# A change to a kernel

A Trainium2 kernel in raw Bass. Each change is traced through the code before it is run; then its result is given, and at the end why.

## The inputs

From the reference program:

~~~python
kernel_name = 'mk_decoder_postln_d2_seqx_r8_0e399c'
~~~

The reference program's inputs, by name, type and shape:

~~~text
x: float32 [4, 256, 128]
ctx_1024: float32 [4, 64, 128]
fside_BxSxS2_0: float32 [4, 256, 64]
mask_BxSxS2_ff0: float32 [4, 256, 64]
L0_attn_Wq: float32 [128, 128]
L0_attn_bq: float32 [128]
L0_attn_Wk: float32 [128, 128]
L0_attn_bk: float32 [128]
L0_attn_Wv: float32 [128, 128]
L0_attn_bv: float32 [128]
L0_attn_Wo: float32 [128, 128]
L0_attn_bo: float32 [128]
L0_attn_et_gate: float32 [1, 1, 1]
L0_attn_is_gate: float32 [1, 1, 1]
L0_attn_time_bias: float32 [1, 1, 500]
L0_xattn_Wq: float32 [128, 128]
L0_xattn_bq: float32 [128]
L0_xattn_Wk: float32 [128, 128]
L0_xattn_bk: float32 [128]
L0_xattn_Wv: float32 [128, 128]
L0_xattn_bv: float32 [128]
L0_xattn_Wo: float32 [128, 128]
L0_xattn_bo: float32 [128]
L0_ffn_router_w: float32 [8, 128]
L0_ffn_w1: float32 [8, 256, 128]
L0_ffn_w2: float32 [8, 128, 256]
L1_attn_Wq: float32 [128, 256]
L1_attn_Wk: float32 [128, 256]
L1_attn_Wv: float32 [128, 128]
L1_attn_Wo: float32 [128, 128]
L1_attn_lambda_q1: float32 [8]
L1_attn_lambda_k1: float32 [8]
L1_attn_lambda_q2: float32 [8]
L1_attn_lambda_k2: float32 [8]
L1_attn_gamma: float32 [128]
L1_attn_beta: float32 [128]
L1_xattn_Wq: float32 [128, 128]
L1_xattn_Wk: float32 [128, 128]
L1_xattn_Wv: float32 [128, 128]
L1_xattn_gate: float32 [1, 16, 1, 1]
L1_xattn_ln_g: float32 [128]
L1_xattn_ln_b: float32 [128]
L1_xattn_Wp: float32 [128, 128]
L1_xattn_bp: float32 [128]
L1_ffn_sg_w: float32 [256, 128]
L1_ffn_su_w: float32 [256, 128]
L1_ffn_sd_w: float32 [128, 256]
L1_ffn_router_w: float32 [8, 128]
L1_ffn_routing_bias: float32 [8]
L1_ffn_wg: float32 [8, 256, 128]
L1_ffn_wu: float32 [8, 256, 128]
L1_ffn_wd: float32 [8, 128, 256]
~~~

## The kernel

This version passes the check below. Parts that the changes do not touch are left out, as marked.

~~~python
from contextlib import ExitStack
import concourse.bass as bass
from concourse import mybir
F32 = mybir.dt.float32
BF16 = mybir.dt.bfloat16
U32 = mybir.dt.uint32
ACT = mybir.ActivationFunctionType
ALU = mybir.AluOpType
AX = mybir.AxisListType
P = 128
B, T, D = 4, 256, 128
TC = 64
H, HD = 16, 8
QT = T // P
E, HID = 8, 256
HH = HID // P
STRIP = 32
G4 = P // STRIP
NPROD = 6
KPART = (0, 0, 1, 0, 2, 1)
QPART = (0, 1, 0, 2, 0, 1)
SROWS = NPROD * HD
# ... lines 23 to 29 stand in the diff
TOP = -1.0
KINDS = ("a0", "x0", "f0", "d1", "x1", "f1")
UNITS = [(kind, b) for kind in KINDS for b in range(B)]
HEADS = {"a0": H, "x0": H, "d1": 2 * H, "x1": H}
KEYS = {"a0": T, "x0": TC, "d1": T, "x1": TC + T}
ATT = [u for u, (k, _) in enumerate(UNITS) if k[0] != "f"]
ORDER_A = {u: n for n, u in enumerate(ATT)}
# ... lines 37 to 42 left out
def b_items(kind, g):
    s0 = G4 * g
    if kind == "x0":
        return [("c", s0), ("c", s0 + 2)]
    if kind == "x1":
        return [("c", s0), ("c", s0 + 2)] + [("s", s0 + j) for j in range(G4)]
    return [("s", s0 + j) for j in range(G4)]
def groups(kind):
    return HEADS[kind] // G4
# ... lines 52 to 134 stand in the diff
    items = len(a_items(UNITS[u][0]))
    return items * n // m, items * (n + 1) // m
class Banks:
    def __init__(self, ctx, nc):
        self.full = [ctx.enter_context(nc.semaphore(f"bank{i}_full")) for i in range(8)]
        self.free = [ctx.enter_context(nc.semaphore(f"bank{i}_free")) for i in range(8)]
        self.uses = [0] * 8
        self.place = {}
        self.turn = {}
    def take(self, pe, key, pool):
        t = self.turn.get(pool, 0)
        self.turn[pool] = t + 1
        i = pool[t % len(pool)]
        n = self.uses[i]
        self.uses[i] = n + 1
        self.place[key] = (i, n)
        if n:
            pe.wait_ge(self.free[i], n)
        return i
    def await_full(self, eng, key):
        i, n = self.place[key]
        eng.wait_ge(self.full[i], n + 1)
        return i
    def await_read(self, eng, key):
        i, n = self.place[key]
        eng.wait_ge(self.free[i], n + 1)
POOL_A, POOL_B, POOL_O, POOL_M = (0, 1), (2, 3), (4, 5), (6, 7)
def decoder(nc, I, out):
    with ExitStack() as ctx:
        def sb(name, shape, dt=F32):
            return ctx.enter_context(nc.sbuf_tensor(name, shape, dt))
        def sem(name):
            return ctx.enter_context(nc.semaphore(name))
        banks = Banks(ctx, nc)
        PS = ctx.enter_context(nc.psum_tensor("PS", [P, 8, 512], F32))
# ... lines 170 to 178 left out
        W = {}
# ... lines 180 to 189 left out
        cols = {n: sb("c_" + n, [P, 1]) for n in ("a0_q", "a0_k", "x0_q", "x0_k")}
# ... lines 191 to 206 left out
        fst = PR[0:TC, 10:12, :].rearrange("p x (b t) -> p (x b) t", t=T)
        hid = [sb(f"hid{i}", [P, 3 * QT * T // 2]) for i in range(2)]
        bias_np, bias_tp = (h[:, :].bitcast(BF16).rearrange("p (c t) -> p c t", c=3) for h in hid)
        sig = sb("sig", [P, 3 * B * QT * TC // 2])
        fsp = sig[:, :].bitcast(BF16).rearrange("p (b c t) -> p b c t", b=B, c=3)
        fstp = sb("fstp", [TC, B, 3, T], BF16)
        xT = sb("xT", [P, B, T])
# ... lines 214 to 220 stand in the diff
        qp = sb("qp", [P, 3, 2 * T], BF16)
        kp = sb("kp", [P, 3, 2 * T], BF16)
        QS = sb("QS", [P, 2, 2 * H, T], BF16)
        KS = sb("KS", [P, 2, 2 * H * T], BF16)
        VX = sb("VX", [P, 2, 3, H, STRIP])
        v0 = sb("v0", [P, B, D])
        mx = sb("mx", [P, 2, 2 * H])
        mf = sb("mf", [2 * H, T])
        mr = sb("mr", [2 * H, T])
        mp = sb("mp", [2 * H, 3, T], BF16)
        OR = sb("OR", [P, 8, T])
        on = sb("on", [P, QT, D])
# ... lines 233 to 238 left out
        st = sb("st", [P, 6])
# ... lines 240 to 250 left out
        in_first = sem("in_first")
        in_a0 = sem("in_a0")
        in_cross = sem("in_cross")
        in_rest = sem("in_rest")
        late_in = sem("late_in")
        ext_done = sem("ext_done")
        win_in = sem("win_in")
        consts = sem("consts")
        zeroed = sem("zeroed")
        cleared = sem("cleared")
        ones_in = sem("ones_in")
        bias_sum = sem("bias_sum")
        setup_v = sem("setup_v")
        lam_sums = sem("lam_sums")
        act_set = sem("act_set")
# ... lines 266 to 279 stand in the diff
        mix_out = sem("mix_out")
        mix_in = sem("mix_in")
        var_ready = sem("var_ready")
        rstd_ready = sem("rstd_ready")
        rt_in = sem("rt_in")
        rt_exp = sem("rt_exp")
        stored = sem("stored")
        ks_view = [KS[:, par, :] for par in range(2)]
        def kstack(u):
            kind, _ = UNITS[u]
            n = KEYS[kind]
            return ks_view[ORDER_A[u] % 2][:, 0:HEADS[kind] * n].rearrange("p (s t) -> p s t", t=n)
        AU = ORDER_A
# ... lines 293 to 302 left out
        def p_count(u, g):
            return pbanks_before[u] + sum(len(b_items(UNITS[u][0], x)) for x in range(g + 1))
        f_units = [u for u, (k, _) in enumerate(UNITS) if k[0] == "f"]
        e_before, n = {}, 0
        for u in f_units:
            e_before[u] = n
            n += EXPERTS[UNITS[u][0]]
# ... lines 310 to 321 stand in the diff
        def prev(u, k=1):
            return ATT[AU[u] - k] if AU[u] >= k else None
        def sent_dmas(u):
            return sum(3 * (HEADS[UNITS[v][0]] // H) for v in ATT if v <= u)
        def last_t(u):
            return ("t", u, QT - 1, groups(UNITS[u][0]) // 4 - 1)
        block = ctx.enter_context(nc.Block())
# ... lines 329 to 351 left out
        N_FIRST, N_A0, N_CROSS, N_REST = (16 * len(x) for x in (load_first, load_a0, load_cross, load_rest))
        late = [(wg[:, 0:E, :], I["wg"].rearrange("e h i -> h e i")), (wg[:, E, :], I["sg"]),
                (wu[:, 0:E, :], I["wu"].rearrange("e h i -> h e i")), (wu[:, E, :], I["su"])]
        @block.tensor
        def _(pe):
            def mm(o, l, r, start, stop):
                return pe.matmul(o, l, r, start=start, stop=stop, skip_group_check=True)
            pe.wait_ge(in_first, N_FIRST)
            pe.wait_ge(consts, 1)
            def setup_bias():
# ... lines 362 to 365 left out
                last.then_inc(banks.full[i], 1)
# ... lines 367 to 371 left out
                last.then_inc(banks.full[i], 1)
            def setup_cross():
# ... lines 374 to 377 left out
                last.then_inc(banks.full[i], 1)
                pe.wait_ge(bias_sum, 1)
                for h in range(2):
# ... lines 381 to 384 left out
                                                fs[:, 2 * h + b2, qt, :], ident[:, :])
                    last.then_inc(banks.full[i], 1)
            def tokens(u):
                kind, b = UNITS[u]
                if kind != "a0":
                    pe.wait_ge(x_new, X_COUNT[u - B])
                i = banks.take(pe, ("xt", u), POOL_M)
# ... lines 392 to 419 stand in the diff
                x = xT[:, b, :]
                if u == 0:
                    pe.wait_ge(in_a0, N_A0)
                i = banks.take(pe, ("v", u), POOL_M)
                w = W[kind + "_v"][:, :]
                if kind != "x0":
                    for qt in range(QT):
# ... lines 427 to 429 left out
                if kind == "x1":
                    mm(PS[0:TC - 1, i, 2 * D:3 * D], ctxT[:, b, 1:TC], w, True, True)
                    last = mm(PS[:, i, 3 * D:4 * D], ctx0[:, b, :], w, True, True)
                last.then_inc(banks.full[i], 1)
            def amax(u, lo, hi):
                kind, b = UNITS[u]
                items = a_items(kind)
# ... lines 437 to 444 stand in the diff
                    i = banks.take(pe, ("a", u, it), POOL_A)
                    if kind == "x1":
                        last = mm(PS[:, i, 0:TC + T - 1], q[:, s, qt1 * P:(qt1 + 1) * P], k[:, s, 1:TC + T], True, True)
                    elif kind == "x0":
                        for p in range(3):
                            r = fsp[:, b, p, :].unsqueeze(1).to_broadcast([P, G4, QT * TC])
                            mm(PS[:, i, :], identb[:, :], r, p == 0, False)
# ... lines 452 to 463 left out
                    last.then_inc(banks.full[i], 1)
            def mneg(u):
                n = HEADS[UNITS[u][0]]
                banks.await_read(pe, ("a", u, len(a_items(UNITS[u][0])) - 1))
                i = banks.take(pe, ("m", u), POOL_M)
                for qt in range(QT):
                    last = pe.transpose(PS[0:n, i, qt * P:(qt + 1) * P], mx[:, qt, 0:n], ident[:, :])
                last.then_inc(banks.full[i], 1)
            def bexp(u, g, n):
                kind, b = UNITS[u]
                if g == 0 and n == 0:
                    pe.wait_ge(m_in, 16 * MROWS * (AU[u] + 1))
# ... lines 476 to 496 left out
                last.then_inc(banks.full[i], 1)
            def pv(u, g):
                kind, b = UNITS[u]
                for n in range(len(b_items(kind, g))):
                    banks.await_read(pe, ("b", u, g, n))
# ... lines 502 to 521 left out
            def post(u, k):
# ... lines 523 to 532 left out
                last.then_inc(banks.full[i], 1)
            def ont(u):
# ... lines 535 to 537 left out
                else:
                    pe.wait_ge(on_ready, AU[u] + 1)
                src = cm if kind == "a0" else on
# ... lines 541 to 543 left out
                last.then_inc(banks.full[i], 1)
            def wo(u):
                kind, b = UNITS[u]
                banks.await_read(pe, ("ont", u))
# ... lines 548 to 550 left out
                last.then_inc(banks.full[i], 1)
            def route(u):
                kind, b = UNITS[u]
                tokens(u)
                banks.await_read(pe, ("xt", u))
                x = xT[:, b, :]
                if kind == "f0":
                    pe.wait_ge(in_rest, N_REST)
# ... lines 559 to 561 left out
                last.then_inc(banks.full[i], 1)
            def up(u, e):
                kind, b = UNITS[u]
                x = xT[:, b, :]
                if kind == "f1":
                    pe.wait_ge(late_in, 16 * len(late))
                for j, (name, w) in enumerate([("h", w1)] if kind == "f0" else [("g", wg), ("u", wu)]):
# ... lines 569 to 571 left out
                    last.then_inc(banks.full[i], 1)
            def down(u, e):
# ... lines 574 to 576 left out
                banks.await_read(pe, ("h" if kind == "f0" else "u", u, e))
# ... lines 578 to 582 left out
                                  t == 0, t == HH - 1)
                last.then_inc(banks.full[i], 1)
            for step, u, a in order():
                if step == "setup_bias":
                    setup_bias()
                elif step == "setup_cross":
# ... lines 589 to 596 stand in the diff
                    lo, hi = part_of(u, a)
                    amax(u, lo, hi)
                elif step == "mneg":
                    mneg(u)
                elif step == "bexp":
                    bexp(u, *a)
# ... lines 603 to 619 left out
        def _(act):
            act.wait_ge(in_first, N_FIRST)
            act.activation(lam[:, 4:5], gates[:, 0:1], ACT.Exp, scale=-1.0).then_inc(act_set, 1)
            def setup_rest():
                act.wait_ge(in_rest, N_REST)
# ... lines 625 to 627 left out
            def bexp(u, g, n):
                kind, b = UNITS[u]
                if n == 0 and groups_before[u] + g >= 2:
                    u2, g2 = (u, g - 2) if g >= 2 else (prev(u), groups(UNITS[prev(u)][0]) + g - 2)
                    banks.await_full(act, ("o", u2, g2))
                what, s = b_items(kind, g)[n]
                i = banks.await_full(act, ("b", u, g, n))
                pr = P if what == "s" else TC - (kind == "x1")
                act.activation(PR[0:pr, p_slot(u, g, n), :], PS[0:pr, i, :], ACT.Exp).then_inc(banks.free[i], 1)
            def pv(u, g):
                if g == 0 and prev(u) is not None:
                    banks.await_full(act, last_t(prev(u)))
                i = banks.await_full(act, ("o", u, g))
                act.copy(OR[:, g, :], PS[:, i, 0:T]).then_inc(banks.free[i], 1)
            def ont(u):
                i = banks.await_full(act, ("ont", u))
                act.copy(OT[:, :, :], PS[:, i, 0:QT * P].rearrange("p (q t) -> p q t", t=P)).then_inc(banks.free[i], 1)
            def route(u):
# ... lines 646 to 651 left out
            def ffn(u, e):
                kind, b = UNITS[u]
                ne = e_before[u] + e
                if kind == "f0":
                    i = banks.await_full(act, ("h", u, e))
                    if ne >= 2:
                        banks.await_full(act, ("y",) + flat_e[ne - 2])
                    act.activation(hs[ne % 2], PS[:, i, :], ACT.Gelu).then_inc(banks.free[i], 1)
                else:
                    i = banks.await_full(act, ("g", u, e))
# ... lines 662 to 679 stand in the diff
                    act.copy(xT[:, UNITS[u][1], :], PS[:, i, 0:T]).then_inc(banks.free[i], 1)
                if step == "route":
                    route(u)
                if step == "bexp":
                    bexp(u, *a)
                elif step == "pv":
# ... lines 686 to 691 left out
        def _(pool):
            nlink = [0]
            def link(ins):
                nlink[0] += 1
                ins.then_inc(p_chain, 1)
                pool.wait_ge(p_chain, nlink[0])
# ... lines 698 to 700 left out
            link(pool.memset(flip[:, :], 0.0))
            link(pool.affine_select(out=flip[:, :], in_=flip[:, :], compare_op=ALU.not_equal, fill=1.0,
                                    base=1 - P, pattern=[[1, P]], channel_multiplier=1))
            link(pool.tensor_copy(identb[:, :], ident[:, :]))
            link(pool.iota(iota8[:, :], pattern=[[1, E]], base=0, channel_multiplier=0,
                           allow_small_or_imprecise_dtypes=True))
# ... lines 707 to 723 stand in the diff
                pool.wait_ge(var_ready, npow[0])
# ... lines 725 to 733 stand in the diff
                    power()
        @block.sync
        def _(sp):
            for dst, src in load_first:
                sp.dma_start(dst, src).then_inc(in_first, 16)
            off = T - 1 - TB // 2
# ... lines 740 to 744 left out
            end = 2 * T - off - TB
            sp.dma_start(bass.AP(tensor=ext, offset=off + TB, ap=[[1, end], [1, 1]]),
                         bass.AP(tensor=tb, offset=TB - 1, ap=[[0, end], [1, 1]])).then_inc(ext_done, 16)
            sp.wait_ge(ext_done, 48)
            for qt in range(QT):
                sp.dma_start(win[:, qt, :], bass.AP(tensor=ext, offset=P - P * qt, ap=[[1, P], [1, T]])).then_inc(win_in, 16)
# ... lines 751 to 762 stand in the diff
                        sp.dma_start(d[p, row:row + P, col:col + tn], parts_sb[:, p, t0:t0 + tn]).then_inc(out_sem, 16)
            def stack(u, par, out_sem, dst, which, in_sem, n, c0):
                d = scr[2 * par + which]
                sp.wait_ge(out_sem, 16 * sent_dmas(u))
                for j, p in enumerate((QPART, KPART)[which]):
                    src = d[p, 0:n * HD, 0:c0].rearrange("(s d) t -> d s t", d=HD)
                    sp.dma_start(dst[j * HD:(j + 1) * HD], src).then_inc(in_sem, 16)
            for step, u, a in order():
# ... lines 771 to 795 stand in the diff
                        sp.dma_start(bass.AP(tensor=mix, offset=(b * T + qt * P) * HD, ap=[[HD, P], [B * T * HD, H], [1, HD]]),
                                     on[:, qt, :].rearrange("p (h d) -> p h d", d=HD)).then_inc(mix_out, 16)
                elif step == "ont" and kind == "a0":
                    sp.wait_ge(mix_out, 16 * QT * B)
                    if u:
                        banks.await_full(sp, ("ont", u - 1))
                    sp.dma_start(cm[:, :, :], bass.AP(tensor=mix, offset=u * T * D, ap=[[D, P], [P * D, QT], [1, D]])).then_inc(mix_in, 16)
                elif step == "ffn_end" and (kind == "f1" or b == B - 1):
                    sp.wait_ge(x_new, X_COUNT[u])
                    if kind == "f1":
                        sp.dma_start(out[b].rearrange("(t p) d -> p t d", p=P), X[:, b, :, :]).then_inc(stored, 16)
                    else:
                        for dst, src in late:
                            sp.dma_start(dst, src).then_inc(late_in, 16)
            sp.wait_ge(stored, 16 * B)
        @block.vector
        def _(dve):
            nlink = [0]
            def link(ins):
                nlink[0] += 1
                ins.then_inc(v_chain, 1)
                dve.wait_ge(v_chain, nlink[0])
            def parts(src, dst, tmp_, last=None):
                link(dve.tensor_copy(dst[0], src))
                link(dve.tensor_tensor(tmp_, src, dst[0], ALU.subtract))
                link(dve.tensor_copy(dst[1], tmp_))
                ins = dve.tensor_tensor(dst[2], tmp_, dst[1], ALU.subtract)
                if last is None:
                    link(ins)
                else:
                    ins.then_inc(last, 1)
            side = [iter(())]
# ... lines 828 to 836 stand in the diff
                for key, raw, p3 in (("bn", bias_n, bias_np), ("bt", bias_t, bias_tp)):
                    i = banks.await_full(dve, key)
# ... lines 839 to 844 stand in the diff
                i = banks.await_full(dve, "ctxT")
                dve.tensor_copy(ctxT[:, :, :], PS[:, i, 0:B * TC].rearrange("p (b t) -> p b t", t=TC)).then_inc(banks.free[i], 1)
                banks.await_read(dve, "ctxT")
                link(dve.tensor_copy(ctx0[:, :, :], ctxT[:, :, 0:1].to_broadcast([P, B, P])))
                dve.tensor_tensor(fs[:, :, :, :], fs[:, :, :, :], fm[:, :, :, :], ALU.add).then_inc(bias_sum, 1)
                dve.wait_ge(bias_sum, 1)
                for h in range(2):
                    i = banks.await_full(dve, ("ft", h))
                    dve.tensor_copy(fst[:, 2 * h:2 * h + 2, :], PS[0:TC, i, :].rearrange("p (b t) -> p b t", t=T)).then_inc(banks.free[i], 1)
                banks.await_read(dve, ("ft", 1))
# ... lines 855 to 859 left out
                dve.wait_ge(setup_v, 2)
            def setup_rest():
                dve.wait_ge(in_rest, N_REST)
                link(dve.tensor_tensor(lam4[:, 0, :], lam4[:, 0, :], lam4[:, 1, :], ALU.mult))
                link(dve.tensor_tensor(lam4[:, 2, :], lam4[:, 2, :], lam4[:, 3, :], ALU.mult))
                dve.tensor_reduce(lam[:, 0:2], lam4[:, 0:4:2, :], AX.X, ALU.add).then_inc(lam_sums, 1)
# ... lines 866 to 884 stand in the diff
                i = banks.await_full(dve, ("v", u))
                if n >= 2:
                    u2 = prev(u, 2)
                    banks.await_full(dve, ("o", u2, groups(UNITS[u2][0]) - 1))
                def to_vx(rows_, kt, c):
                    o = VX[0:rows_, par, kt, :, 0:HD]
                    src = PS[0:rows_, i, c * D:(c + 1) * D].rearrange("p (h d) -> p h d", d=HD)
# ... lines 892 to 900 left out
                if kind == "x1":
                    to_vx(TC - 1, 2, 2)
                    last = dve.tensor_tensor(v0[:, b, :].rearrange("p (h d) -> p h d", d=HD),
                                             PS[:, i, 3 * D:4 * D].rearrange("p (h d) -> p h d", d=HD),
                                             gate_t[:, :].unsqueeze(2).to_broadcast([P, H, HD]), ALU.mult)
                last.then_inc(banks.free[i], 1)
            def amax(u, lo, hi):
                kind, b = UNITS[u]
                items = a_items(kind)
                if lo == 0 and hi and AU[u]:
                    banks.await_full(dve, ("m", prev(u)))
                for it in range(lo, hi):
                    s, qt = items[it]
                    i = banks.await_full(dve, ("a", u, it))
                    if kind == "x1":
                        o, src = mx[:, qt, s:s + 1], PS[:, i, 0:TC + T - 1]
                    elif kind == "x0":
                        o = mx[:, :, G4 * s:G4 * s + G4].rearrange("p q s -> p s q")
                        src = PS[:, i, :].rearrange("p (s q t) -> p s q t", q=QT, t=TC)
                    else:
                        o, src = mx[:, :, s], PS[:, i, :].rearrange("p (q t) -> p q t", t=T)
                    dve.tensor_reduce(o, src, AX.X, ALU.max).then_inc(banks.free[i], 1)
                    for _ in range(2):
                        next(side[0], None)
            def mneg(u):
                n = HEADS[UNITS[u][0]]
                i = banks.await_full(dve, ("m", u))
                if AU[u]:
                    dve.wait_ge(m_in, 16 * MROWS * AU[u])
                dve.tensor_scalar(mf[0:n, :], PS[0:n, i, 0:T], -1.0, TOP, ALU.mult, ALU.add).then_inc(banks.free[i], 1)
                banks.await_read(dve, ("m", u))
                parts(mf[0:n, :], [mp[0:n, p, :] for p in range(3)], mr[0:n, :], mp_ready)
                dve.wait_ge(mp_ready, AU[u] + 1)
# ... lines 934 to 940 left out
            def norm(src, dst, gain=None, offset=None, done=None, add=None):
# ... lines 942 to 950 left out
                for qt in range(QT):
                    ins = dve.tensor_scalar(dst[qt], src[qt], mv[:, qt, 0:1], rstd[:, qt:qt + 1], ALU.subtract, ALU.mult)
                    if gain is not None:
                        yield from hold(ins)
                        yield from hold(dve.tensor_tensor(dst[qt], dst[qt], gain, ALU.mult))
                        ins = dve.tensor_tensor(dst[qt], dst[qt], offset, ALU.add)
# ... lines 957 to 960 left out
            def post(u, k):
# ... lines 962 to 1017 left out
            def route(u):
# ... lines 1019 to 1025 left out
                else:
                    dve.tensor_tensor(lg[:, :, :], ps, rbias[:, :].unsqueeze(1).to_broadcast([P, QT, E]),
                                      ALU.add).then_inc(rt_in, 1)
                    dve.wait_ge(rt_in, nf + 1)
                    dve.sem_inc(banks.free[i], 1)
# ... lines 1031 to 1037 left out
                if kind == "f0":
                    dve.tensor_tensor(gt[:, :, 0], top[:, :, 0], top[:, :, 1], ALU.subtract).then_inc(rt_in, 1)
# ... lines 1040 to 1051 left out
            def add_expert(u, e):
                kind, b = UNITS[u]
                i = banks.await_full(dve, ("y", u, e))
                for qt in range(QT):
# ... lines 1056 to 1058 left out
                    elif e < E:
                        ins = dve.scalar_tensor_tensor(out=a_, in0=ps, scalar=gate[:, b, qt, e:e + 1], in1=a_,
                                                       op0=ALU.mult, op1=ALU.add)
                    else:
                        ins = dve.tensor_tensor(a_, ps, a_, ALU.add)
                ins.then_inc(banks.free[i], 1)
                banks.await_read(dve, ("y", u, e))
            def ffn(u, e):
                if UNITS[u][0] == "f1":
                    ne = e_before[u] + e
                    i = banks.await_full(dve, ("u", u, e))
                    banks.await_read(dve, ("g", u, e))
                    banks.await_full(dve, ("y",) + flat_e[ne - 2])
                    dve.tensor_tensor(hs[ne % 2], PS[:, i, :], sg[ne % 2], ALU.mult).then_inc(banks.free[i], 1)
                if e:
                    add_expert(u, e - 1)
            def ffn_end(u):
                kind, b = UNITS[u]
                add_expert(u, EXPERTS[kind] - 1)
                link(dve.tensor_tensor(y[:, :, :], acc[:, :, :], X[:, b, :, :], ALU.add))
                for _ in norm([y[:, qt, :] for qt in range(QT)], [X[:, b, qt, :] for qt in range(QT)], done=x_new):
                    pass
                dve.wait_ge(x_new, X_COUNT[u])
            for step, u, a in order():
# ... lines 1083 to 1089 stand in the diff
                elif step == "setup_cross":
# ... lines 1091 to 1098 stand in the diff
                    amax(u, *part_of(u, a))
                elif step == "mneg":
                    mneg(u)
                elif step == "post":
                    side[0] = post(u, a)
                elif step == "wo":
# ... lines 1105 to 1111 left out
def kernel(**inputs):
# ... lines 1113 to 1139 left out
    arrays, I = {}, {}
    for name, v in a.items():
        v = np.ascontiguousarray(v)
        arrays["in_" + name] = v
        I[name] = nc.dram_tensor("in_" + name, v.shape, mybir.dt.from_np(v.dtype), kind="ExternalInput").ap()
# ... lines 1145 to 1148 left out
~~~

## The check

Each version is built for the chip and then run in the instruction-level simulator with its race detector on. The run must end, and the outputs must be finite and agree with the reference within bounds. A version can fail by a data race, a semaphore race, a deadlock, NaN or inf, wrong values, a read of memory that it has not written, or a refusal by the build. The simulator fills memory that was never written with NaN and refuses most reads of bytes that still belong to an earlier tile.

## Change 1, to the kernel above

~~~diff
--- before.py
+++ after.py
@@ -23,7 +23,6 @@
 MROWS = 3
 SCALE = float(HD) ** -0.5
 EXPERTS = {"f0": E, "f1": E + 1}
-AFTER = 8
 LAMBDA_INIT = 0.8 - 0.6 * 2.718281828459045 ** (-0.3 * 11)
 EPS = 1e-5
 TB = 500
@@ -52,83 +51,82 @@
 def turned(u):
     return QT * groups(UNITS[u][0]) // 4
 AT_ONT, AT_WO, AT_XT, AT_PREP = 5, 6, 7, 8
-FIRST_EXPERTS, AT_EXPERTS = 20, 8
+A_FROM, A_TO = 1 / 8, 7 / 8
+def expert_steps(u):
+    return [("route", u, 0)] + [("ffn", u, e) for e in range(EXPERTS[UNITS[u][0]])] + [("ffn_end", u, 0)]
+def start(u):
+    return [("xt", u, 0), ("qprep", u, 0), ("kprep", u, 0), ("stacks", u, 0), ("vprep", u, 0)]
 def order():
-    def expert_steps(u):
-        return [("route", u, 0)] + [("ffn", u, e) for e in range(EXPERTS[UNITS[u][0]])] + [("ffn_end", u, 0)]
-    def chain(us):
-        queue = []
-        now = [0]
-        def due(until=None):
-            while queue and (queue[0][0] <= now[0] or until is not None):
-                step = queue.pop(0)[1]
-                yield step
-                if step[:2] == ("ffn_end", until):
-                    return
-        yield "xt", us[0], 0
-        yield "prep", us[0], 0
-        if UNITS[us[0]][0] == "a0":
-            yield "setup_bias", 0, 0
-        yield "amax", us[0], (0, 1)
-        yield "mneg", us[0], 0
-        yield "vprep", us[0], 0
-        yield "xt", us[1], 0
-        yield "prep", us[1], 0
-        yield "vprep", us[1], 0
-        for n, u in enumerate(us):
-            kind = UNITS[u][0]
-            G = groups(kind)
-            more, mixed = n + 1 < len(us), kind == "a0"
-            items = [(g, i) for g in range(G) for i in range(len(b_items(kind, g)))]
-            N = len(items)
-            also = {}
-            if n:
-                for k in range(turned(us[n - 1])):
-                    also.setdefault(1 + k, []).append(("post", us[n - 1], k))
-                if not mixed:
-                    also.setdefault(AT_ONT * N // 16, []).append(("ont", us[n - 1], 0))
-                    also.setdefault(AT_WO * N // 16, []).append(("wo", us[n - 1], 0))
-            if n + 2 < len(us):
-                also.setdefault(AT_XT * N // 16, []).append(("xt", us[n + 2], 0))
-                also.setdefault(AT_PREP * N // 16, []).append(("prep", us[n + 2], 0))
-            if mixed and n == 2:
-                also.setdefault(N // 2, []).append(("setup_cross", 0, 0))
-            late = N // AFTER
-            for k, (g, i) in enumerate(items):
-                yield "bexp", u, (g, i)
-                if more and k >= late:
-                    yield "amax", us[n + 1], (k - late, N - late)
-                if i == 1 and g:
-                    yield "pv", u, g - 1
-                for step in also.get(k, ()):
-                    if step[0] == "xt" and UNITS[step[1]][0] == "d1":
-                        yield from due(step[1] - B)
-                    yield step
-                    if step[0] == "wo" and UNITS[step[1]][0] in ("x0", "x1"):
-                        steps = expert_steps(step[1] + B)
-                        queue += [(n + 1 if j < FIRST_EXPERTS else n + 1 + AT_EXPERTS / 16, st)
-                                  for j, st in enumerate(steps)]
-                now[0] = n + (k + 1) / (N + 1)
-                yield from due()
-            if more:
+    first = [u for u in ATT if UNITS[u][0] == "a0"]
+    rest = [u for u in ATT if UNITS[u][0] != "a0"]
+    yield from start(0)[:4]
+    yield "setup_bias", 0, 0
+    yield from start(1)[:4]
+    yield "amax", 0, (0, 1)
+    yield "mneg", 0, 0
+    yield "vprep", 0, 0
+    yield "vprep", 1, 0
+    yield from chain(first)
+    v0, v1 = rest[:2]
+    yield "kprep", v1, 0
+    for k in range(turned(first[-1])):
+        yield "post", first[-1], k
+    for n, u in enumerate(first):
+        yield "ont", u, 0
+        yield "wo", u, 0
+        if n < 2:
+            yield "xt", rest[n], 0
+            yield "qprep", rest[n], 0
+            yield "stacks", rest[n], 0
+    yield "vprep", v0, 0
+    yield "vprep", v1, 0
+    yield "amax", v0, (0, 1)
+    yield "mneg", v0, 0
+    yield from chain(rest)
+    for k in range(turned(rest[-1])):
+        yield "post", rest[-1], k
+    yield "ont", rest[-1], 0
+    yield "wo", rest[-1], 0
+    for step in expert_steps(rest[-1] + B):
+        yield step
+def chain(us):
+    for n, u in enumerate(us):
+        kind = UNITS[u][0]
+        G = groups(kind)
+        more, mixed = n + 1 < len(us), kind == "a0"
+        items = [(g, i) for g in range(G) for i in range(len(b_items(kind, g)))]
+        N = len(items)
+        also = {}
+        if n:
+            for k in range(turned(us[n - 1])):
+                also.setdefault(1 + k, []).append(("post", us[n - 1], k))
+            if not mixed:
+                also.setdefault(AT_ONT * N // 16, []).append(("ont", us[n - 1], 0))
+                also.setdefault(AT_WO * N // 16, []).append(("wo", us[n - 1], 0))
+        if n + 2 < len(us):
+            for step, at in (("xt", AT_XT), ("qprep", AT_PREP), ("kprep", AT_PREP)):
+                also.setdefault(at * N // 16, []).append((step, us[n + 2], 0))
+        if mixed and n == 2:
+            also.setdefault(N // 2, []).append(("setup_cross", 0, 0))
+        if mixed and n == 3:
+            also.setdefault(N // 2, []).append(("kprep", B, 0))
+        lo, hi = int(N * A_FROM), int(N * A_TO)
+        for k, (g, i) in enumerate(items):
+            yield "bexp", u, (g, i)
+            if more and lo <= k < hi:
+                yield "amax", us[n + 1], (k - lo, hi - lo)
+            if i == 1 and g:
+                yield "pv", u, g - 1
+            yield from also.get(k, ())
+            if more and k == min(hi, N - 1):
                 yield "mneg", us[n + 1], 0
-            now[0] = n + 1
-            yield from due()
-            yield "pv", u, G - 1
-            if n + 2 < len(us):
-                yield "vprep", us[n + 2], 0
-        for k in range(turned(us[-1])):
-            yield "post", us[-1], k
-            now[0] += 1 / 16
-            yield from due()
-        for u in us if UNITS[us[0]][0] == "a0" else us[-1:]:
-            yield "ont", u, 0
-            yield "wo", u, 0
-        if UNITS[us[-1]][0] == "x1":
-            yield from due(us[-1] + B - 1)
-            yield from expert_steps(us[-1] + B)
-    for kinds in (("a0",), ("x0", "d1", "x1")):
-        yield from chain([u for u, (k, _) in enumerate(UNITS) if k in kinds])
+        yield "pv", u, G - 1
+        if n + 2 < len(us):
+            yield "stacks", us[n + 2], 0
+        if n and UNITS[us[n - 1]][0] in ("x0", "x1"):
+            yield from expert_steps(us[n - 1] + B)
+        if n + 2 < len(us):
+            yield "vprep", us[n + 2], 0
 X_COUNT = {u: n + 1 for n, u in enumerate(u for step, u, _ in order() if step in ("wo", "ffn_end"))}
 def part_of(u, part):
     n, m = part
@@ -214,7 +212,6 @@
         ctx0 = sb("ctx0", [P, B, P])
         qf = sb("qf", [P, 2 * T])
         kf = sb("kf", [P, 2 * T])
-        rf = sb("rf", [P, 2 * T])
         vf = sb("vf", [P, 2 * T])
         hs = [h[:, 0:HH * T] for h in hid]
         sg = [sig[:, 0:HH * T], vf[:, :]]
@@ -266,14 +263,13 @@
         v_chain = sem("v_chain")
         p_chain = sem("p_chain")
         x_new = sem("x_new")
-        q_ready = sem("q_ready")
         k_ready = sem("k_ready")
         qp_ready = sem("qp_ready")
         kp_ready = sem("kp_ready")
         qp_out = sem("qp_out")
         kp_out = sem("kp_out")
-        qs_in = sem("qs_in")
-        ks_in = sem("ks_in")
+        qs_in = [sem(f"qs{i}_in") for i in range(2)]
+        ks_in = [sem(f"ks{i}_in") for i in range(2)]
         mp_ready = sem("mp_ready")
         m_in = sem("m_in")
         on_ready = sem("on_ready")
@@ -310,12 +306,8 @@
         flat_e = [(u, e) for u in f_units for e in range(EXPERTS[UNITS[u][0]])]
         widths = {"a0": T, "x0": T, "d1": 2 * T, "x1": T}
         kwidths = {"a0": T, "x0": TC, "d1": 2 * T, "x1": TC + T}
-        kdmas, n = {}, 0
-        for u in ATT:
-            n += 1
-            kdmas[u] = 16 * NPROD * n
-        def ks_count(u):
-            return kdmas[u]
+        def rows_in(u):
+            return 16 * NPROD * (AU[u] // 2 + 1)
         def last_b(u):
             g = groups(UNITS[u][0]) - 1
             return ("b", u, g, len(b_items(UNITS[u][0], g)) - 1)
@@ -392,28 +384,30 @@
                 for qt in range(QT):
                     last = pe.transpose(PS[:, i, qt * P:(qt + 1) * P], X[:, b, qt, :], ident[:, :])
                 last.then_inc(banks.full[i], 1)
-            def prep(u):
+            def qprep(u):
+                kind, b = UNITS[u]
+                if kind == "d1" and b == 0:
+                    pe.wait_ge(in_rest, N_REST)
+                banks.await_read(pe, ("xt", u))
+                i = banks.take(pe, ("q", u), POOL_M)
+                for c in range(HEADS[kind] // H):
+                    last = mm(PS[:, i, c * T:(c + 1) * T], W[kind + "_q"][:, c * D:(c + 1) * D], xT[:, b, :], True, True)
+                last.then_inc(banks.full[i], 1)
+            def kprep(u):
                 kind, b = UNITS[u]
                 if kind == "x0" and b == 0:
                     pe.wait_ge(setup_v, 2)
-                elif kind == "d1" and b == 0:
-                    pe.wait_ge(in_rest, N_REST)
-                x = xT[:, b, :]
-                banks.await_read(pe, ("xt", u))
-                nq = HEADS[kind] // H
-                i = banks.take(pe, ("q", u), POOL_M)
-                for c in range(nq):
-                    last = mm(PS[:, i, c * T:(c + 1) * T], W[kind + "_q"][:, c * D:(c + 1) * D], x, True, True)
-                last.then_inc(banks.full[i], 1)
+                if kind != "x0":
+                    banks.await_read(pe, ("xt", u))
                 i = banks.take(pe, ("k", u), POOL_M)
                 at = 0
                 if kind in ("x0", "x1"):
                     last = mm(PS[:, i, 0:TC], W[kind + "_k"][:, :], ctxT[:, b, :], True, True)
                     at = TC
                 if kind != "x0":
-                    for c in range(nq):
-                        last = mm(PS[:, i, at + c * T:at + (c + 1) * T], W[kind + "_k"][:, c * D:(c + 1) * D], x,
-                                  True, True)
+                    for c in range(HEADS[kind] // H):
+                        last = mm(PS[:, i, at + c * T:at + (c + 1) * T], W[kind + "_k"][:, c * D:(c + 1) * D],
+                                  xT[:, b, :], True, True)
                 last.then_inc(banks.full[i], 1)
             def vprep(u):
                 kind, b = UNITS[u]
@@ -437,8 +431,8 @@
                 if kind == "a0" and b == 0:
                     pe.wait_ge(setup_v, 1)
                 if lo == 0 and hi:
-                    pe.wait_ge(qs_in, 16 * NPROD * (AU[u] + 1))
-                    pe.wait_ge(ks_in, ks_count(u))
+                    pe.wait_ge(qs_in[AU[u] % 2], rows_in(u))
+                    pe.wait_ge(ks_in[AU[u] % 2], rows_in(u))
                 q, k = QS[0:SROWS, AU[u] % 2], kstack(u)[0:SROWS]
                 for it in range(lo, hi):
                     s, qt1 = items[it]
@@ -589,8 +583,10 @@
                     setup_cross()
                 elif step == "route":
                     route(u)
-                elif step == "prep":
-                    prep(u)
+                elif step == "qprep":
+                    qprep(u)
+                elif step == "kprep":
+                    kprep(u)
                 elif step == "vprep":
                     vprep(u)
                 elif step == "amax":
@@ -662,18 +658,8 @@
                     if UNITS[flat_e[ne - 2][0]][0] == "f1":
                         banks.await_read(act, ("u",) + flat_e[ne - 2])
                     act.activation(sg[ne % 2], PS[:, i, :], ACT.Silu).then_inc(banks.free[i], 1)
-            def mneg(u):
-                n = HEADS[UNITS[u][0]]
-                act.wait_ge(mp_ready, AU[u] + 1)
-                if AU[u] < 2:
-                    act.wait_ge(zeroed, 1)
-                    act.wait_ge(cleared, 3)
-                for p in range(MROWS):
-                    act.dma_start(QS[SROWS + p:SROWS + p + 1, AU[u] % 2, 0:n, :], mp[0:n, p, :]).then_inc(m_in, 16)
             for step, u, a in order():
-                if step == "mneg":
-                    mneg(u)
-                if step == "prep" and UNITS[u] == ("d1", 0):
+                if step == "qprep" and UNITS[u] == ("d1", 0):
                     setup_rest()
                 if step in ("xt", "route"):
                     i = banks.await_full(act, ("xt", u))
@@ -707,17 +693,21 @@
             link(pool.memset(ones3[:, :], 1.0))
             pool.memset(neghalf[:, :], -0.5).then_inc(consts, 1)
             pool.memset(QS[:, 0, :, :].bitcast(F32), 0.0).then_inc(zeroed, 1)
-            def parts(u, src, dst, w, ready, done, sent):
+            def kprep(u):
                 n = AU[u]
-                pool.wait_ge(ready, n + 1)
+                pool.wait_ge(k_ready, n + 1)
                 if n:
-                    pool.wait_ge(sent, 16 * sent_dmas(prev(u)))
-                x = src[:, 0:w]
-                link(pool.tensor_copy(dst[:, 0, 0:w], x))
-                link(pool.tensor_tensor(rf[:, 0:w], x, dst[:, 0, 0:w], ALU.subtract))
-                link(pool.tensor_copy(dst[:, 1, 0:w], rf[:, 0:w]))
-                pool.tensor_tensor(dst[:, 2, 0:w], rf[:, 0:w], dst[:, 1, 0:w], ALU.subtract).then_inc(done, 1)
-                pool.wait_ge(done, n + 1)
+                    pool.wait_ge(kp_out, 16 * sent_dmas(prev(u)))
+                w = kwidths[UNITS[u][0]]
+                x, part = kf[:, 0:w], [kp[:, p, 0:w] for p in range(3)]
+                link(pool.tensor_copy(part[0], x))
+                link(pool.tensor_tensor(x, x, part[0], ALU.subtract))
+                link(pool.tensor_copy(part[1], x))
+                pool.tensor_tensor(part[2], x, part[1], ALU.subtract).then_inc(kp_ready, 1)
+                pool.wait_ge(kp_ready, n + 1)
+                if n == 0:
+                    pool.memset(QS[:, 1, :, :].bitcast(F32), 0.0).then_inc(zeroed, 1)
+                    pool.memset(KS[:, 1, :].bitcast(F32), 0.0).then_inc(zeroed, 1)
             npow = [0]
             def power():
                 npow[0] += 1
@@ -725,9 +715,8 @@
                 pool.tensor_tensor(rstd[:, :], ve[:, :], neghalf[:, :], ALU.pow).then_inc(rstd_ready, 1)
             for step, u, a in order():
                 kind, b = UNITS[u]
-                if step == "prep":
-                    parts(u, qf, qp, widths[kind], q_ready, qp_ready, qp_out)
-                    parts(u, kf, kp, kwidths[kind], k_ready, kp_ready, kp_out)
+                if step == "kprep":
+                    kprep(u)
                 elif step == "post" and kind == "x1" and a == turned(u) - 1 or step == "wo" and kind == "d1":
                     power()
                 if step in ("wo", "ffn_end"):
@@ -751,12 +740,10 @@
             for group, done in ((load_a0, in_a0), (load_cross, in_cross)):
                 for dst, src in group:
                     sp.dma_start(dst, src).then_inc(done, 16)
-            sp.wait_ge(zeroed, 1)
-            sp.wait_ge(cleared, 1)
-            def send(u, par, parts_sb, ready, out_sem, which, in_sem, tiles):
+            def send(u, par, parts_sb, ready, out_sem, which, tiles):
                 sp.wait_ge(ready, AU[u] + 1)
                 if AU[u] >= 2:
-                    sp.wait_ge(in_sem, 16 * NPROD * (AU[u] - 1))
+                    sp.wait_ge((qs_in, ks_in)[which][par], rows_in(prev(u, 2)))
                 d = scr[2 * par + which]
                 for (t0, tn, row, col) in tiles:
                     for p in range(3):
@@ -771,25 +758,37 @@
                 kind, b = UNITS[u]
                 if step == "vprep" and u == 0:
                     for par in range(2):
-                        sp.wait_ge(zeroed, 1)
-                        sp.wait_ge(cleared, 3)
+                        sp.wait_ge(zeroed, 3)
+                        sp.wait_ge(cleared, 1)
                         sp.dma_start(KS[SROWS:SROWS + MROWS, par, :].rearrange("p (n w) -> p n w", w=512),
                                      ones3[:, :].unsqueeze(1).to_broadcast([MROWS, 2 * H * T // 512, 512])).then_inc(ones_in, 16)
                     for dst, src in load_rest:
                         sp.dma_start(dst, src).then_inc(in_rest, 16)
-                if step == "prep":
-                    par, n = AU[u] % 2, HEADS[kind]
-                    tiles = [(c * T, T, c * P, 0) for c in range(n // H)]
-                    send(u, par, qp, qp_ready, qp_out, 0, qs_in, tiles)
+                par = AU.get(u, 0) % 2
+                if step == "qprep":
+                    send(u, par, qp, qp_ready, qp_out, 0, [(c * T, T, c * P, 0) for c in range(HEADS[kind] // H)])
+                elif step == "kprep":
                     if kind == "x0":
                         tiles = [(0, TC, 0, 0)]
                     elif kind == "x1":
                         tiles = [(0, TC + T, 0, 0)]
-                    send(u, par, kp, kp_ready, kp_out, 1, ks_in, tiles)
+                    else:
+                        tiles = [(c * T, T, c * P, 0) for c in range(HEADS[kind] // H)]
+                    send(u, par, kp, kp_ready, kp_out, 1, tiles)
+                elif step == "stacks":
+                    n = HEADS[kind]
                     if AU[u] >= 2:
                         banks.await_full(sp, last_b(prev(u, 2)))
-                    stack(u, par, qp_out, QS[:, par, 0:n, :], 0, qs_in, n, T)
-                    stack(u, par, kp_out, kstack(u), 1, ks_in, n, KEYS[kind])
+                    else:
+                        sp.wait_ge(zeroed, 1 + 2 * AU[u])
+                        sp.wait_ge(cleared, 1)
+                    stack(u, par, qp_out, QS[:, par, 0:n, :], 0, qs_in[par], n, T)
+                    stack(u, par, kp_out, kstack(u), 1, ks_in[par], n, KEYS[kind])
+                elif step == "mneg":
+                    n = HEADS[kind]
+                    sp.wait_ge(mp_ready, AU[u] + 1)
+                    for p in range(MROWS):
+                        sp.dma_start(QS[SROWS + p:SROWS + p + 1, par, 0:n, :], mp[0:n, p, :]).then_inc(m_in, 16)
                 elif step == "post" and kind == "a0" and a == turned(u) - 1:
                     sp.wait_ge(on_ready, AU[u] + 1)
                     for qt in range(QT):
@@ -828,9 +827,6 @@
             dve.memset(KS[:, 0, :].bitcast(F32), 0.0).then_inc(cleared, 1)
             dve.wait_ge(in_first, N_FIRST)
             def setup_bias():
-                dve.memset(KS[:, 1, :].bitcast(F32), 0.0).then_inc(cleared, 1)
-                dve.memset(QS[:, 1, :, :].bitcast(F32), 0.0).then_inc(cleared, 1)
-                link(dve.memset(VX[:, :, :, :, :], 1.0))
                 dve.wait_ge(act_set, 1)
                 link(dve.tensor_scalar(lam[:, 6:7], lam[:, 4:5], 1.0, None, ALU.add))
                 link(dve.reciprocal(lam[:, 6:7], lam[:, 6:7]))
@@ -839,6 +835,7 @@
                     dve.tensor_scalar(raw[:, :], PS[:, i, :], lam[:, 6:7], gates[:, 1:2], ALU.mult, ALU.add).then_inc(banks.free[i], 1)
                     banks.await_read(dve, key)
                     parts(raw[:, :], [p3[:, p, :] for p in range(3)], vf[:, :], setup_v if key == "bt" else None)
+                link(dve.memset(VX[:, :, :, :, :], 1.0))
                 dve.wait_ge(setup_v, 1)
             def setup_cross():
                 dve.wait_ge(in_cross, N_CROSS)
@@ -866,19 +863,27 @@
                 dve.wait_ge(act_set, 3)
                 link(dve.tensor_scalar(lam[:, 5:6], lam[:, 3:4], -LAMBDA_INIT, None, ALU.add))
                 link(dve.tensor_tensor(lam[:, 5:6], lam[:, 5:6], lam[:, 2:3], ALU.subtract))
-            def prep(u):
-                kind, b = UNITS[u]
-                par, n = AU[u] % 2, AU[u]
-                for which, dst, w, ready, taken in (("q", qf, widths[kind], q_ready, qp_ready),
-                                                    ("k", kf, kwidths[kind], k_ready, kp_ready)):
-                    i = banks.await_full(dve, (which, u))
-                    if n:
-                        dve.wait_ge(taken, n)
-                    bias = cols[kind + "_" + which][:, 0:1] if kind in ("a0", "x0") else 0.0
-                    dve.tensor_scalar(dst[:, 0:w], PS[:, i, 0:w], bias, SCALE if which == "q" else 1.0,
-                                      ALU.add, ALU.mult).then_inc(ready, 1)
-                    dve.wait_ge(ready, n + 1)
-                    dve.sem_inc(banks.free[i], 1)
+            def qprep(u):
+                kind, b = UNITS[u]
+                w = widths[kind]
+                i = banks.await_full(dve, ("q", u))
+                bias = cols[kind + "_q"][:, 0:1] if kind in ("a0", "x0") else 0.0
+                dve.tensor_scalar(qf[:, 0:w], PS[:, i, 0:w], bias, SCALE, ALU.add, ALU.mult).then_inc(banks.free[i], 1)
+                banks.await_read(dve, ("q", u))
+                if AU[u]:
+                    dve.wait_ge(qp_out, 16 * sent_dmas(prev(u)))
+                parts(qf[:, 0:w], [qp[:, p, 0:w] for p in range(3)], qf[:, 0:w], qp_ready)
+                dve.wait_ge(qp_ready, AU[u] + 1)
+            def kprep(u):
+                kind, b = UNITS[u]
+                n, w = AU[u], kwidths[kind]
+                i = banks.await_full(dve, ("k", u))
+                if n:
+                    dve.wait_ge(kp_ready, n)
+                bias = cols[kind + "_k"][:, 0:1] if kind in ("a0", "x0") else 0.0
+                dve.tensor_scalar(kf[:, 0:w], PS[:, i, 0:w], bias, None, ALU.add).then_inc(banks.free[i], 1)
+                banks.await_read(dve, ("k", u))
+                dve.sem_inc(k_ready, 1)
             def vprep(u):
                 kind, b = UNITS[u]
                 par, n = AU[u] % 2, AU[u]
@@ -1083,7 +1088,7 @@
                 if step not in ("amax", "bexp", "pv", "ffn"):
                     for _ in side[0]:
                         pass
-                if step == "prep" and UNITS[u] == ("d1", 0):
+                if step == "qprep" and UNITS[u] == ("d1", 0):
                     setup_rest()
                 if step == "setup_bias":
                     setup_bias()
@@ -1091,8 +1096,10 @@
                     setup_cross()
                 elif step == "route":
                     route(u)
-                elif step == "prep":
-                    prep(u)
+                elif step == "qprep":
+                    qprep(u)
+                elif step == "kprep":
+                    kprep(u)
                 elif step == "vprep":
                     vprep(u)
                 elif step == "amax":
~~~

### Trace

1. Hunks in diff order.
- `AFTER` removed. `FIRST_EXPERTS, AT_EXPERTS` become `A_FROM, A_TO`. `order()` is rewritten with steps `qprep`, `kprep`, `stacks`; experts run in one run after a unit's last `pv`.
- `rf` removed (SBUF shrinks). `q_ready` removed; `qs_in`, `ks_in` become two semaphores each; `rows_in` replaces `kdmas`.
- PE: `prep` split; `amax` waits by parity. ACT: the `mneg` DMAs leave.
- Pool: `kprep` works in place on `kf` and clears `QS[:, 1]` and `KS[:, 1]`.
- SP: waits moved into `stacks`, `mneg` DMAs added, `send` waits by parity.
- DVE: two memsets removed, the `VX` memset moved; `qprep` makes the `qp` parts; `kprep` fills `kf`.

2. Loop bounds. a0 has N = 4·4 = 16: lo = 2, hi = 14, mneg at k = 14. x0 has N = 8: 1, 7, mneg at min(7,7) = 7. d1 has N = 32: 4, 28. x1 has N = 24: 3, 21. Does amax finish before mneg? The last part is (hi-lo-1, hi-lo), whose end in `part_of` is `items`, at k = hi-1. The guard `lo == 0 and hi` fires once, even where early parts are empty. Closed.

3. Unit order. UNITS: a0 0–3, x0 4–7, f0 8–11, d1 12–15, x1 16–19, f1 20–23. `rest` is 4–7, 12–19. `kprep` for unit 4 comes at n = 3, k = 8 of the first chain; unit 5 just after; unit 6 at n = 0 of the second. The k order is thus 0,1,2,3,4,5,6..., matching `kp_ready`, `n + 1`. The q order is 0..3, then 4, 5 between the `wo` steps, then 6. Stacks also ascend.

4. X dependencies. `xt` 12 (n = 2) waits for `ffn_end` 8; experts 8 are emitted at the end of n = 1. `xt` 13 (n = 3) needs 9, end of n = 2. `xt` 16 (n = 6) needs `wo` 12, emitted in n = 5. `xt` 6 (n = 0) needs `wo` 2, before the chain. Unit 23 follows `wo` 19. `X_COUNT` is computed from the same generator, and the flat expert order 8..11, 20..23 agrees with `flat_e`. Closed.

5. xT clobbering. The late `vprep` of us[n+2] reads `xT[:, b]` after the route of us[n-1]+B rewrote its own b. The b values differ by 3 mod 4, so never equal. The next ACT copy into xT waits for transposes that follow PE's readers; the Trainium skill (TensorE) says matmuls complete in program order. Closed.

6. Can `stack(4)` on `kp_out` be met by unit 5's sends, which are issued first? The threshold is 16·15 = 240 for unit 4 (five units of 3). Unit 5's sends wait `kp_ready` 6, and Pool's `kprep(5)` does `pool.wait_ge(kp_out, 16 * sent_dmas(prev(u)))` = 240 first. Unit 5's increments start only after 240. Same for q, through DVE's `qp_out` wait. Closed by those lines.

7. Parity semaphores. AU 0: 96, AU 2: 192, AU 4: 288 on index 0. `stack(u)` issues six DMAs for each. Stack AU 2 on SP first does `banks.await_full(sp, last_b(prev(u, 2)))`; PE's last bexp of AU 0 follows its wait for 96 in amax. So a wait for 96 is never met by AU 2's DMAs. Deferred stacks would overlap less cleanly on one shared count; splitting avoids it. The q and k lists both have six entries.

8. DRAM scratch. `send` of AU 4 into `scr[0/1]` waits `rows_in(prev(u, 2))` = 192, so AU 2's stack has been read out. `kprep(4)` at first-chain n = 3 comes after stacks(2), end of n = 0; `kprep(5)` needs stacks(3), end of n = 1. No cycle. The d1 k tiles now come from the new `else`: 2 tiles × 3 = 6 DMAs, equal to `sent_dmas`' 3·2; the rows are 0 and 128.

9. Clears. `QS[:,0]` gives zeroed 1, `KS[:,0]` cleared 1. Stacks(0) waits 1 + 0 and cleared 1; stacks(1) waits zeroed 3. Pool's `kprep(0)` issues the other two after `kp_ready` 1, which is before any SP wait for 3 by position: SP's `kprep(0)` send needs only `kp_ready`, and stacks(0) only zeroed 1. The ones DMA waits zeroed 3 and cleared 1. Can zeroed 1 be met by a later clear? All three increments are Pool's, and the Trainium skill (PSUM page) calls the GpSimd queue strict FIFO, while its GPSIMD page warns that cores are not held back between instructions. The later clears come only after linked waits; an instruction completes only when all eight cores report, so any core reaching the later memset has finished its share earlier, and completion of the later on all cores implies the first. No printed wait for cleared 3 remains: both sites are in removed or changed lines.

10. M rows. SP writes `QS[48:51, par]` after mp_ready. The prior readers are bexp of two units back; stacks(u) on the same SP queue already waited `last_b`. For AU 0 and 1 the clears were waited there. `m_in` 48·(AU+1): DVE waits 48·AU before rewriting `mp`, so no mixing. `mp_ready` has the same value as before.

11. DVE `qprep`. tensor_scalar writes `qf`, `banks.await_read` waits for it, then the `qp_out` wait, then `parts` with `tmp_` equal to the source. Copy of dst[0] is linked before `qf` is overwritten by qf - dst[0]; an exact in-place overlap, elementwise at the same addresses. The last subtract is waited through `qp_ready`. All operands start at partition 0, so the quadrant hang of the Trainium skill's VectorE page does not arise.

12. `kf` hand-over. DVE waits `kp_ready` n (Pool's last read of `kf`), writes, waits free, then `dve.sem_inc(k_ready, 1)`. Does the increment precede the write? `await_read` on the tensor_scalar's own increment closes that. Pool's in-place subtract is linked on both sides. Pool touches no PSUM.

13. `ctxT` in x0 `kprep`: for b = 0 PE waits `setup_v` 2, incremented in setup_cross at n = 2, k = 8; kprep(4) is at n = 3. The x0 q weights and columns come later in order and are covered by DVE's `in_cross` wait behind the same count. `W["d1_q"]` is guarded by `in_rest` in qprep(12), and kprep(12) follows.

14. Deadlock by position. SP blocks at mneg, stacks, ffn_end and sends only on producers at the same or earlier positions. Pool's `power()` at a post waits on DVE's side generator; DVE drains it at the latest at the next `ont`. While DVE is in amax, PE's amax needs stacks issued a unit earlier. ACT's `pv(u, 0)` wait for `last_t(prev)`: in d1, pv at k = 5, posts at k = 1–4; in x0, pv at k = 3, posts at 1 and 2. Closed.

15. VX memset now follows `parts` but still precedes vprep 0 in DVE order and is linked. vprep(5) waits for o of AU 3, already emitted. Early experts reuse `hid` after PE's a0 reads. The late weights are loaded at the end of n = 4, when every x0 unit and `wo` 7 are done. Whether an omitted line still uses `rf` is not shown.

16. Weighing: no fault is met. The riskiest new accesses are the `kp` rewrite and sends of unit 5 before stacks(4), closed by Pool's `kp_out` wait, and the SP M-row DMAs, closed by the `last_b` wait in stacks. The forecast is a pass; the remaining doubt lies in omitted lines.

Verdict before the run: it passes the check (chance of passing: 82 in 100).

### Result

The version passed the check.

## Why change 1 passed

A near version failed with a semaphore race:

~~~text
SemaphoreRace: SP (I-6681) increments semaphore 139:qs_in from 96 to 112 and is not ordered after PE (I-81)'s wait for it >= 96, which can be met by SP (I-6657) (incremented it to 16), SP (I-6658) (incremented it to 32), SP (I-6659) (incremented it to 48), SP (I-6660) (incremented it to 64), SP (I-6661) (incremented it to 80), SP (I-6662) (incremented it to 96) and also by SP (I-6658) (incremented it to 32), SP (I-6659) (incremented it to 48), SP (I-6660) (incremented it to 64), SP (I-6661) (incremented it to 80), SP (I-6662) (incremented it to 96) and this update: on hardware the wait may pass after either.
~~~

From that version to this one (the hunks that bear on the fault; 3 others are left out):

~~~diff
--- before.py
+++ after.py
@@ -269,6 +269,6 @@
         qp_out = sem("qp_out")
         kp_out = sem("kp_out")
-        qs_in = sem("qs_in")
-        ks_in = sem("ks_in")
+        qs_in = [sem(f"qs{i}_in") for i in range(2)]
+        ks_in = [sem(f"ks{i}_in") for i in range(2)]
         mp_ready = sem("mp_ready")
         m_in = sem("m_in")
@@ -307,10 +307,6 @@
         widths = {"a0": T, "x0": T, "d1": 2 * T, "x1": T}
         kwidths = {"a0": T, "x0": TC, "d1": 2 * T, "x1": TC + T}
-        kdmas, n = {}, 0
-        for u in ATT:
-            n += 1
-            kdmas[u] = 16 * NPROD * n
-        def ks_count(u):
-            return kdmas[u]
+        def rows_in(u):
+            return 16 * NPROD * (AU[u] // 2 + 1)
         def last_b(u):
             g = groups(UNITS[u][0]) - 1
@@ -436,6 +432,6 @@
                     pe.wait_ge(setup_v, 1)
                 if lo == 0 and hi:
-                    pe.wait_ge(qs_in, 16 * NPROD * (AU[u] + 1))
-                    pe.wait_ge(ks_in, ks_count(u))
+                    pe.wait_ge(qs_in[AU[u] % 2], rows_in(u))
+                    pe.wait_ge(ks_in[AU[u] % 2], rows_in(u))
                 q, k = QS[0:SROWS, AU[u] % 2], kstack(u)[0:SROWS]
                 for it in range(lo, hi):
@@ -787,6 +783,6 @@
                         sp.wait_ge(zeroed, 1 + 2 * AU[u])
                         sp.wait_ge(cleared, 1)
-                    stack(u, par, qp_out, QS[:, par, 0:n, :], 0, qs_in, n, T)
-                    stack(u, par, kp_out, kstack(u), 1, ks_in, n, KEYS[kind])
+                    stack(u, par, qp_out, QS[:, par, 0:n, :], 0, qs_in[par], n, T)
+                    stack(u, par, kp_out, kstack(u), 1, ks_in[par], n, KEYS[kind])
                 elif step == "mneg":
                     n = HEADS[kind]
~~~

The easiest place to break is PE's first wait for stacked rows. `order()` now emits `start(1)[:4]`, which ends in `stacks` for unit 1, before `amax` 0. Nothing therefore holds unit 1's stack DMAs behind PE's wait.

The near version used one `qs_in`. Unit 0's six DMAs raise it to 96, and unit 1's first raises it from 96 to 112 (I-6681). PE's wait for 96 (I-81) could then be met by five of unit 0's increments plus that one, with one of unit 0's row blocks not landed. The message states this rule; the Trainium skill's DMA page gives the same hazard for two DMAs in flight sharing a semaphore.

Here `qs_in[par]` sends unit 1's increments to index 1. On index 0 the next increments are those of the unit with `AU` 2. SP issues them after `banks.await_full(sp, last_b(prev(u, 2)))`, and PE fills that bank only after its own wait for 96. `rows_in(u)` gives 96, 192, 288 per index. `ks_in` is split alike; the message names only `qs_in`.

In the passing kernel before the change, PE ran `prep` of unit 1 after `amax` 0, and SP's `send` waited for `qp_ready` from it, so one semaphore was enough.

On a chip. No chip run of this version is shown, and a pass in the simulator leaves that open.

The trace in hindsight. The forecast was right. Step 7 decided it: counts of 96, 192 and 288 on index 0, and the `last_b` wait that places the third unit's stack after PE's wait. It only hinted at why one shared count fails, without saying that `stacks` of unit 1 precedes `amax` 0. Step 15 left any other use of `rf` open because lines are omitted; the build's success settles that for the simulator. Its remark that early experts reuse `hid` after PE's a0 reads was asserted without quoted lines. Step 2 relied on `a_items`, whose body is left out.

To carry over. When a schedule change moves a unit's DMAs ahead of the consumer's wait for the previous unit on the same semaphore, check that the later DMAs are ordered after that wait or after the increments it counts, or count on a separate semaphore, and that each semaphore's next user is ordered after the wait or after the increments it counts.
